# A change to a kernel

A Trainium2 kernel in raw Bass. Each change is traced through the code before it is run; then its result is given, and at the end why.

## The inputs

From the reference program:

~~~python
kernel_name = 'mk_adj_ffn_d1_adj_r2_1af256'
~~~

The reference program's inputs, by name, type and shape:

~~~text
x: float32 [8192, 128]
adj: float32 [8192, 8192]
L0_gnn_gcn_w: float32 [128, 128]
L0_gnn_gcn_b: float32 [128]
L0_gnn_ln_g: float32 [128]
L0_gnn_ln_b: float32 [128]
L0_gnn_w_in: float32 [128, 512]
L0_gnn_conv_w: float32 [256, 4]
L0_gnn_conv_b: float32 [256]
L0_gnn_w_xp: float32 [256, 40]
L0_gnn_w_dt: float32 [8, 256]
L0_gnn_b_dt: float32 [256]
L0_gnn_A_log: float32 [256, 16]
L0_gnn_D_skip: float32 [256]
L0_gnn_w_out: float32 [256, 128]
L0_ffn_W1: float32 [128, 512]
L0_ffn_b1: float32 [512]
L0_ffn_Wg: float32 [512, 8]
L0_ffn_bg: float32 [8]
L0_ffn_Wd: float32 [8, 512, 128]
L0_ffn_bd: float32 [8, 128]
~~~

## The kernel

This version passes the check below. Parts that the changes do not touch are left out, as marked.

~~~python
from contextlib import ExitStack
import concourse.bass as bass
from concourse import mybir
P = 128
T = 512
SLOTS = 16
GROUP = 2
RING = 4
BC_RING = 4
EPS = 1e-5
TAPS = 4
EXPERTS = 8
PICKS = 4
# ... lines 14 to 31 stand in the diff
F32R = mybir.dt.float32r
# ... lines 33 to 37 left out
COLS = {}
# ... lines 39 to 44 left out
def gnn_mamba_moe(nc, x_rows, x_cols, adj, vecs, consts, sel, gcn_w, w_in, w_xp, w_dt, w_out, W1, Wg, Wd, bd, out):
    J = x_rows.shape[1]
    N = x_cols.shape[1]
    TILES = N // T
    GROUPS = J // GROUP
    BLOCKS = T // P
    BATCHES = TILES - 4
    SPACE = EXPERTS * 2048
    assert TILES % 2 == 0 and TILES >= 6 and GROUPS % RING == 0 and GROUP * GROUPS == J
    with ExitStack() as ctx:
# ... lines 55 to 60 left out
        ident, center, mean = const_sb[:, 0, :], const_sb[:, 1, :], const_sb[:, 2, :]
        gcn_sb = sb("gcn_sb", [P, P])
        win_sb = sb("win_sb", [P, 4, P])
        w1_sb = sb("w1_sb", [P, 4, P])
        wxp_sb = sb("wxp_sb", [P, 2, P])
        wdt_sb = sb("wdt_sb", [40, 2, P])
# ... lines 67 to 70 left out
        eps_col = sb("eps_col", [P, 1])
        fold, bg_col = sb("fold", [P, EXPERTS]), sb("bg_col", [P, 1])
        nodes = sb("nodes", [P, J, P])
        ring = sb("ring", [P, RING, GROUP, T])
        front_a = sb("front_a", [P, T])
        front_b = sb("front_b", [P, T])
        conv_in = sb("conv_in", [P, 2, TAPS - 1 + T])
        z_sb = sb("z_sb", [P, 2, 2, T])
        u_sb = sb("u_sb", [P, 2, T])
        soft = sb("soft", [P, 2, T])
        dt_sb = sb("dt_sb", [P, 2, 2, T])
        dtu_sb = sb("dtu_sb", [P, 2, T])
        low_sb = sb("low_sb", [40, T])
        rows_sb = sb("rows_sb", [2 * SLOTS, T])
        bc_ring = sb("bc_ring", [P, BC_RING, 2, T])
        bc_dram = nc.dram_tensor("bc_dram", (2, SLOTS, 2, T), F32)
        decay = sb("decay", [P, 2, 2, T])
        hidden = sb("hidden", [P, 2, 2, T])
        h_c = sb("h_c", [P, 2, 2, T])
        state = sb("state", [P, 2, SLOTS])
        y_sum = sb("y_sum", [P, 2, T])
        y_gated = soft
        x_tile = sb("x_tile", [P, BLOCKS, P])
        xn_cols = soft[:, 0]
        H = sb("H", [P, 4, T])
# ... lines 96 to 151 left out
        ps_adj = bank("ps_adj")
        inject = bank("inject", 2)
        ps_f = bank("ps_f", 2)
        ps_y = bank("ps_y")
        ps_e = bank("ps_e", 2)
        x_flat = x_rows.rearrange("p j c -> (p j) c")
        def vec(name, j=0, n=1):
            first = COLS[name][0] + j
# ... lines 160 to 167 stand in the diff
            return (got[:, 0], got[:, 1], got_late[:, 0], got_late[:, 1], got[:, 0])[f]
        def experts_of(f):
# ... lines 170 to 177 stand in the diff
            return ap.unsqueeze(2).broadcast_to([P, EXPERTS, PICKS])
        def over_turns(ap):
            return ap.rearrange("p e m -> p (e m)").unsqueeze(1).broadcast_to([P, PICKS, EXPERTS * PICKS])
# ... lines 181 to 185 left out
        def sem(name, per=1):
# ... lines 187 to 191 left out
        ring_in = [sem(f"ring_in{r}") for r in range(RING)]
        adj_used = sem("adj_used", GROUPS)
# ... lines 194 to 197 left out
        node_sum, node_cen, node_sq, node_var, node_ready = (
            sem("node_sum"), sem("node_cen"), sem("node_sq"), sem("node_var"), sem("node_ready"))
        node_ln, node_rstd = sem("node_ln"), sem("node_rstd")
        agg_ready, gcn_done, gcn_ready = sem("agg_ready"), sem("gcn_done"), sem("gcn_ready")
        cen_done, sq_ready, var_done = sem("cen_done"), sem("sq_ready"), sem("var_done")
        ln_ready, rstd_ready, hn_ready = sem("ln_ready"), sem("rstd_ready"), sem("hn_ready")
        xz_done, xz_ready, tail_ready = sem("xz_done", 4), sem("xz_ready", 4), sem("tail_ready")
        conv_first, conv_step = sem("conv_first", 2), sem("conv_step", 2 * (TAPS - 1))
        u_ready, dbc_done = sem("u_ready"), sem("dbc_done")
        rows_ready, low_ready, rows_out = sem("rows_ready"), sem("low_ready"), sem("rows_out", 16)
        bc_in = [sem(f"bc_in{k}", 16 * SLOTS // BC_RING) for k in range(BC_RING)]
        dt_done, abs_ready, relu_ready, exp_ready, soft_ready, dt_ready, dtu_ready = (
            sem("dt_done", 2), sem("abs_ready", 2), sem("relu_ready", 2), sem("exp_ready", 2), sem("soft_ready", 2),
            sem("dt_ready"), sem("dtu_ready"))
        decay_ready, inject_ready, scan_ready = (
            sem("decay_ready", SLOTS), sem("inject_ready", SLOTS), sem("scan_ready", SLOTS))
        hc_ready, state_ready, y_step = sem("hc_ready", SLOTS), sem("state_ready", SLOTS), sem("y_step", SLOTS)
# ... lines 215 to 219 left out
        h_done, h_ready, logit_done = sem("h_done", 4), sem("h_ready", 4), sem("logit_done")
# ... lines 221 to 231 left out
        class Count:
            def __init__(self, eng, i):
                self.eng, self.i = eng, i
            def value(self, s, d, n):
                v = (self.i + d) * PER[s.name] + n
                return v if v > 0 else None
            def landed(self, pair, d, r):
                self.wait(pair[r], d, 16 * PICKS - 8 * PICKS * r)
            def wait(self, s, d, n):
                v = self.value(s, d, n)
                if v is not None:
# ... lines 243 to 262 stand in the diff
                return ((0, s + 1),) if mamba else ()
# ... lines 264 to 266 left out
        def _(sp):
            def small_weights():
                sp.wait_ge(pad_ready, 1)
# ... lines 270 to 295 left out
            def body(i, p, adjacency, front, mamba, ffn, scatter, batch, late):
                c = Count(sp, i)
                q = 1 - p
                if i == TILES - 2:
                    sp.wait_ge(adj_used, GROUPS * TILES)
                    sp.dma_start(wd_dense, Wd).then_inc(dense_in, 16)
# ... lines 302 to 312 stand in the diff
                        fill_first_blocks()
                    if i == 3 and s % 2 == 0:
                        expert_row(s // 2)
                    if s == 0 and i == 4:
                        sp.wait_ge(table_in, 16 * 2 * EXPERTS)
                        sp.wait_ge(part_step, 6)
                        sp.dma_start(wd_rows.ap()[:, 0:3, 4 * P:],
                                     bd_parts[:].bitcast(F32)).then_inc(part_in, 16)
                    if s == 9 and batch:
                        sp.wait_ge(zero_in, 16)
# ... lines 323 to 330 left out
                    if s == 13 and i == TILES - 1:
                        fill_behind_tails()
                        c.wait(scat_in, -1, 16 * BLOCKS)
                        sp.wait_ge(swept, 16 * EXPERTS)
# ... lines 335 to 337 left out
                        late_experts(0, -2)
# ... lines 339 to 345 stand in the diff
                            dma.wait_op(x1_ready, used, "sem-ge")
                        dma.then_inc(x_in, 16)
            def late_rows(f):
                sp.wait_ge(flush_step, 15 * f + 15)
                load_rows(rows_of(f), 2 + f, row_late[f])
            def late_experts(f, d):
                if d is not None:
                    Count(sp, BATCHES + f).wait(by_done, d, PICKS)
# ... lines 354 to 366 left out
        def _(pool):
# ... lines 368 to 381 left out
            def scatter_out(r, j):
                nc.gpsimd.indirect_dma_start(
# ... lines 384 to 390 stand in the diff
                for s in range(SLOTS):
                    if late and s in out_slots:
                        c.wait(o_ready, -5, PICKS + 1)
                    if scatter and s == 1:
# ... lines 395 to 399 left out
                    if fast and s in (6, 7):
                        c.wait(dest_step, -1, 5)
                        c.wait(xn_ready, -1, BLOCKS)
                        c.wait(id_step, -1, 1)
# ... lines 404 to 415 stand in the diff
                    if scatter and s in ((1, 2) if fast else (1, 2, 3, 4)):
# ... lines 417 to 431 left out
        def _(act):
# ... lines 433 to 437 left out
            for e in range(9):
# ... lines 439 to 444 left out
                if e:
                    act.wait_ge(node_var, e)
                    rstd = row_rstd[:, (e - 1) * part:e * part]
                    nc.scalar.activation(rstd, rstd, ACT.Ln, bias=eps_col[:, 0:1], scale=1.0 / P).then_inc(node_ln, 1)
                    act.wait_ge(node_ln, e)
                    nc.scalar.activation(rstd, rstd, ACT.Exp, scale=-0.5).then_inc(node_rstd, 1)
            act.wait_ge(weights_in, 16 * 10)
            nc.scalar.activation(negA[:].rearrange("p a b -> p (a b)"), vec("A_log", 0, 32), ACT.Exp
                                 ).then_inc(start_a, 1)
            act.wait_ge(start_p, 1)
            nc.scalar.copy(xz_bias[:], ps_y[:, 0, 0:4]).then_inc(start_a, 1)
            act.wait_ge(start_a, 2)
            act.wait_ge(start_v, 12)
# ... lines 458 to 515 stand in the diff
                                             ).then_inc(ln2_ready, 1)
                        c.wait(ln2_ready, -1, 1)
                        nc.scalar.activation(rstd2[:], rstd2[:], ACT.Exp, scale=-0.5).then_inc(rstd2_ready, 1)
                    if ffn and s == (2 if fast else 5):
                        c.wait(stat_step, -1, 2 * BLOCKS + 1)
                        for b in range(BLOCKS):
                            nc.scalar.activation(xn_rows[:, q, b], x1_rows[:, q, b], ACT.Identity,
                                                 bias=shift[:, b:b + 1], scale=rstd2[:, b:b + 1]).then_inc(xn_ready, 1)
                    if ffn and s == (3 if fast else 6):
# ... lines 525 to 574 stand in the diff
                        c.wait(bt_done, -4, 1)
                        c.wait(bh_done, -5, 4)
                        nc.scalar.copy(bt_sb[:], ps_e[:, 0]).then_inc(bt_ready, 1)
                    if front and s == f[11]:
                        c.wait(wout_done, 0, 0)
# ... lines 580 to 597 stand in the diff
                    if batch and s in ((6, 7) if fast else (11, 13)):
# ... lines 599 to 666 left out
        def _(dve):
# ... lines 668 to 789 left out
            def residual(c, q):
# ... lines 791 to 793 left out
                nc.vector.tensor_tensor(x1_rows[:, q], ps_y[:, 0].rearrange("p (b c) -> p b c", b=BLOCKS),
                                        x_tile[:], ALU.add).then_inc(x1_ready, 1)
# ... lines 796 to 802 left out
            def norm_shift(c):
                c.wait(rstd2_ready, -1, 1)
# ... lines 805 to 816 stand in the diff
                c.wait(gate_step, -1, 0)
                sums_of = ps_y[:, 0, 0:BLOCKS * EXPERTS].rearrange("p (b e) -> p b e", b=BLOCKS)
# ... lines 819 to 822 left out
            def probability(c, q):
                c.wait(gate_step, -1, 2)
                nc.vector.scalar_tensor_tensor(out=pick[:], in0=logit[:], scalar=0.0,
                                               in1=over_blocks(vec("desc", 0, EXPERTS)), op0=ALU.is_ge,
                                               op1=ALU.mult).then_inc(gate_step, 1)
# ... lines 828 to 835 left out
# ... lines 836 to 854 stand in the diff
# ... lines 855 to 859 left out
                    if batch and s == 1:
                        c.wait(dest_step, -2, 5)
                        c.wait(ctrl_step, -5, 10)
                        c.landed(row_in, -6, p)
                        c.landed(wd_in, -6, p)
                        control(c, -4, p, False)
                    if ffn and not fast and s == 3:
                        residual(c, q)
# ... lines 868 to 904 stand in the diff
                        logits_below_max(c)
                    if ffn and not fast and s == 14:
# ... lines 907 to 922 left out
                    if batch and s == (9 if fast else 15):
# ... lines 924 to 939 stand in the diff
                b, half = u // 2, u % 2
                dve.wait_ge(unit_done, u + 1)
                for n in range(4):
                    e = 4 * half + n
# ... lines 944 to 946 left out
                    if e == 1:
                        step = nc.vector.tensor_scalar_mul(odd_sum, src, w)
# ... lines 949 to 978 left out
        def _(pe):
            def product(dst, pairs):
                for n, (stationary, moving) in enumerate(pairs):
                    last = nc.tensor.matmul(dst, stationary, moving, start=(n == 0), stop=(n == len(pairs) - 1))
                return last
# ... lines 984 to 1015 left out
            def logit_parts():
                for k in range(4):
                    last = product(ps_y[P // 4 * k:P // 4 * (k + 1), 0], [(wg_sb[:, k], H[:, k])])
                last.then_inc(part_logits, 1)
            def logits():
                for b in range(BLOCKS):
                    last = product(ps_y[:, 0, b * EXPERTS:(b + 1) * EXPERTS],
                                   [(front_b[:, b * P:(b + 1) * P], fold[:])])
                last.then_inc(logit_done, 1)
            def logit_parts_of(c):
# ... lines 1026 to 1032 stand in the diff
                for s in range(SLOTS):
                    if ffn and s == 1 and i <= 4:
                        c.wait(y_ready, -1, 1)
# ... lines 1036 to 1065 stand in the diff
                        residual_product()
                    if ffn and s == (3 if fast else 5):
# ... lines 1068 to 1099 stand in the diff
                            logit_parts_of(c)
                        c.wait(cols_ready, -1, 1)
                        logits()
                    if batch and s == (5 if fast else 9):
                        c.landed(row_in, -4, p)
                        c.wait(h_ready, -1, 4)
# ... lines 1106 to 1201 left out
def kernel(**inputs):
# ... lines 1203 to 1207 left out
    x, adj = a["x"], a["adj"]
    N, D = x.shape
    J = N // P
# ... lines 1211 to 1220 left out
        first, n = COLS[name]
        vecs[:, first:first + n] = v
    eye = np.eye(P, dtype=np.float32)
    mean = np.full((P, P), 1.0 / P, np.float32)
# ... lines 1225 to 1230 left out
    for first in (0, 32, 64):
# ... lines 1232 to 1254 left out
~~~

## The check

Each version is built for the chip and then run in the instruction-level simulator with its race detector on. The run must end, and the outputs must be finite and agree with the reference within bounds. A version can fail by a data race, a semaphore race, a deadlock, NaN or inf, wrong values, a read of memory that it has not written, or a refusal by the build. The simulator fills memory that was never written with NaN and refuses most reads of bytes that still belong to an earlier tile.

## Change 1, to the kernel above

~~~diff
--- before.py
+++ after.py
@@ -14,18 +14,23 @@
 FLUSH = 5
 REC = 2 * P + 2
 OUT_SLOTS = (0, 10, 11, 12)
-EVEN = (2,) * SLOTS
 SHARE = (3, 3, 2, 3, 2, 2, 2, 1, 2, 2, 0, 3, 2, 3, 0, 2)
-MAIN = {-2: EVEN, -1: (0, 1, 1, 0, 0, 1, 0, 0, 5, 1, 0, 1, 1, 1, 1, 0),
-        0: (0, 0, 0, 0, 0, 0, 0, 3, 2, 2, 3, 2, 2, 3, 3, 3),
-        1: (0, 0, 0, 2, 2, 2, 2, 2, 2, 2, 2, 2, 2, 2, 2, 2),
-        2: (0, 0, 2, 2, 2, 2, 2, 2, 2, 2, 2, 2, 2, 2, 2, 2),
-        3: (0, 3, 2, 2, 2, 2, 2, 2, 2, 2, 2, 2, 2, 2, 2, 3)}
-LEAD = {0: (4, 3, 3, 3, 3, 3), 1: (4, 3, 2), 2: (3, 3), 3: (4,)}
-FRONT = {0: (7, 7, 7, 7, 8, 8, 9, 10, 11, 12, 12, 13, 14, 15, 15, 15),
-         1: (2, 2, 3, 3, 4, 5, 6, 7, 8, 9, 10, 11, 12, 13, 14, 15),
-         2: (2, 2, 3, 3, 4, 5, 6, 7, 8, 9, 10, 11, 12, 13, 14, 15),
-         3: (1, 1, 2, 3, 4, 5, 6, 7, 8, 9, 10, 11, 12, 13, 14, 15)}
+PLAN = {-3: ((0, 0, (1,) * SLOTS),),
+        -2: ((0, 16, (0, 1, 1, 0, 0, 1, 0, 0, 5, 1, 0, 1, 1, 1, 1, 1)),),
+        -1: ((0, 30, (2,)), (1, 0, (0, 1, 1, 1, 1, 1, 1, 1, 2, 1, 2, 1, 2, 2, 2, 2))),
+        0: ((1, 21, (3, 3, 3, 2)), (2, 0, (0, 0, 0, 0, 0, 0, 0, 0, 0, 1, 1, 1, 1, 2, 2, 2))),
+        1: ((2, 10, (4, 4, 4, 3, 4, 3)), (3, 0, (0, 0, 0, 0, 0, 0, 0, 2, 1, 2, 2, 2, 2, 2, 2, 2))),
+        2: ((3, 17, (4, 4, 4, 3)), (4, 0, (0, 0, 0, 0, 2, 2, 2, 2, 2, 2, 2, 2, 2, 2, 2, 2))),
+        3: ((4, 24, (4, 4)), (5, 0, (0, 0, 2, 2, 2, 2, 2, 2, 2, 2, 2, 2, 2, 2, 2, 2))),
+        4: ((5, 28, (4,)), (6, 0, (0, 3, 2, 3, 2, 2, 2, 1, 2, 2, 0, 3, 2, 3, 0, 2))),
+        5: ((6, 29, (3,)), (7, 0, (0, 3, 2, 3, 2, 2, 2, 1, 2, 2, 1, 3, 2, 3, 0, 2))),
+        6: ((7, 30, (2,)), (8, 0, (1, 3, 2, 3, 2, 2, 2, 1, 2, 2, 1, 3, 2, 3, 1, 2)))}
+FRONT = {-1: (1, 1, 2, 3, 4, 4, 5, 6, 8, 9, 10, 11, 12, 13, 14, 15),
+         0: (4, 4, 5, 6, 7, 7, 8, 9, 11, 12, 12, 13, 14, 15, 15, 15),
+         1: (7, 7, 8, 8, 9, 9, 10, 11, 12, 13, 13, 14, 14, 15, 15, 15),
+         2: (5, 5, 6, 6, 7, 7, 8, 9, 10, 11, 11, 12, 13, 14, 15, 15),
+         3: (3, 3, 4, 4, 5, 5, 6, 7, 8, 9, 10, 11, 12, 13, 14, 15),
+         4: (1, 1, 2, 3, 4, 5, 6, 7, 8, 9, 10, 11, 12, 13, 14, 15)}
 ALU = mybir.AluOpType
 ACT = mybir.ActivationFunctionType
 F32 = mybir.dt.float32
@@ -160,8 +165,8 @@
             return vec_sb[:, first:first + n]
         def scratch(e, n):
             return (hidden, h_c)[e].rearrange("p a b n -> p (a b n)")[:, 0:n * P].rearrange("p (j d) -> p j d", d=P)
-        def h_bank(k):
-            return (ps_e[:, 0], ps_e[:, 1], ps_y[:, 0], ps_f[:, 1])[k]
+        def h_bank(k, late):
+            return (ps_e[:, 0], ps_e[:, 1], ps_y[:, 0], ps_e[:, 0] if late else ps_f[:, 1])[k]
         def lane_of(f):
             return ((front_a, H3, ps_f), (bt_sb, H2, ps_e))[f % 2]
         def rows_of(f):
@@ -170,8 +175,12 @@
             return (wd_ring[:, 0], wd_ring[:, 1], wd_late, wd_ring[:, 0], wd_ring[:, 1])[f]
         def dense_bank(n):
             return (ps_adj[:, 0], inject[:, 0], inject[:, 1], ps_y[:, 0])[n]
-        def over_halves(ap):
-            return ap.unsqueeze(1).broadcast_to([P, 2, T])
+        def over_halves(ap, w):
+            return ap[:, 0:w].unsqueeze(1).broadcast_to([P, 2, w])
+        def width(m):
+            return T // 2 if m < 2 else T
+        def columns_of(m):
+            return slice(T // 2, T) if m == 1 else slice(0, width(m))
         def over_experts(ap):
             return ap.unsqueeze(2).broadcast_to([P, BLOCKS, EXPERTS])
         def over_picks(ap):
@@ -243,20 +252,18 @@
                     self.eng.wait_ge(s, v)
         def stages(i):
             live = lambda k: 0 <= k < TILES
-            return dict(adjacency=live(i + 2), front=live(i + 1), mamba=live(i), ffn=live(i - 1), scatter=live(i - 2),
+            step = lambda m: 0 <= m <= TILES
+            return dict(adjacency=step(i + 3), front=step(i + 2), mamba=step(i + 1), ffn=live(i - 1), scatter=live(i - 2),
                         batch=0 <= i - 4 < BATCHES, late=0 <= i - 5 < BATCHES)
         def bodies(eng, body):
-            for i in range(-2, TILES):
+            for i in range(-3, TILES):
                 body(i, i % 2, **stages(i))
         def groups_at(i, s):
-            found, tile = [], i + 1
-            for table in (LEAD, MAIN):
-                counts = table.get(i, () if table is LEAD else SHARE)
-                if 0 <= tile < TILES and counts:
-                    first = GROUPS - sum(counts) if table is LEAD else 0
+            found = []
+            for tile, first, counts in PLAN.get(i, ((i + 2, 0, SHARE),)):
+                if tile < TILES:
                     at = first + sum(counts[:s])
                     found += [(tile, g) for g in range(at, at + (counts[s] if s < len(counts) else 0))]
-                tile += 1
             return found
         def next_state(s, mamba, front):
             if s + 1 < SLOTS:
@@ -302,11 +309,19 @@
                     sp.dma_start(bd_cells, bd[0:BLOCKS * EXPERTS].rearrange("p b c -> p (b c)")).then_inc(dense_in, 16)
                 for s in range(SLOTS):
                     for tile, g in groups_at(i, s):
-                        dma = sp.dma_start(ring[:, g % RING], adj[tile, g])
-                        used = tile * GROUPS + g - RING + 1
-                        if used > 0:
-                            dma.wait_op(adj_used, used, "sem-ge")
-                        dma.then_inc(ring_in[g % RING], 16)
+                        if tile == 0:
+                            half, pair = g // (GROUPS // 2), 2 * (g % (GROUPS // 2))
+                            part = ring[:, g % RING].rearrange("p a (b n) -> p (a b) n", b=2)
+                            for n in range(2):
+                                dma = sp.dma_start(part[:, GROUP * n:GROUP * (n + 1)],
+                                                   adj[0, pair + n, :, :, half * T // 2:(half + 1) * T // 2])
+                                if g >= RING:
+                                    dma.wait_op(adj_used, g - RING + 1, "sem-ge")
+                                dma.then_inc(ring_in[g % RING], 16)
+                        else:
+                            dma = sp.dma_start(ring[:, g % RING], adj[tile, g])
+                            dma.wait_op(adj_used, tile * GROUPS + g - RING + 1, "sem-ge")
+                            dma.then_inc(ring_in[g % RING], 16)
                         if (tile, g) == (0, RING - 1):
                             small_weights()
                     if i == 1 and s == 0:
@@ -339,7 +354,7 @@
                         late_experts(1, -2)
                         late_rows(2)
                         late_experts(2, None)
-                    if s == (8 if ffn and not front else SLOTS - 1) and mamba:
+                    if s == (8 if ffn and not front else SLOTS - 1) and i >= 0:
                         used = c.value(x1_ready, 0, 0)
                         dma = sp.dma_start(x_tile[:], x_flat[i * T:(i + 1) * T, :].rearrange("(b p) c -> p b c", p=P))
                         if used is not None:
@@ -384,7 +399,7 @@
                     out=out, out_offset=bass.IndirectOffsetOnAxis(ap=out_at[:, r, j:j + 1], axis=0),
                     in_=o_sb[:, r, j], in_offset=None, bounds_check=N - 1, oob_is_err=False).then_inc(out_in[r], 16)
             def body(i, p, adjacency, front, mamba, ffn, scatter, batch, late):
-                c = Count(pool, i)
+                c, st, w = Count(pool, i), Count(pool, i + 1), width(i + 1)
                 q = 1 - p
                 fast = ffn and not front
                 out_slots = (0, 3, 4, 5) if fast else OUT_SLOTS
@@ -404,12 +419,12 @@
                         for b in (2 * s - 12, 2 * s - 11):
                             scatter_rows(q, b)
                     if mamba:
-                        c.wait(scan_ready, 0, s + 1)
+                        st.wait(scan_ready, 0, s + 1)
                         for d, t in next_state(s, mamba, front):
-                            c.wait(inject_ready, d, t + 1)
-                        c.wait(y_step, 0, s - 1)
-                        nc.gpsimd.tensor_tensor(h_c[:, s % 2], hidden[:, s % 2],
-                                                over_halves(bc_ring[:, s % BC_RING, 1]), ALU.mult
+                            st.wait(inject_ready, d, t + 1)
+                        st.wait(y_step, 0, s - 1)
+                        nc.gpsimd.tensor_tensor(h_c[:, s % 2, :, 0:w], hidden[:, s % 2, :, 0:w],
+                                                over_halves(bc_ring[:, s % BC_RING, 1], w), ALU.mult
                                                 ).then_inc(hc_ready, 1)
                     if late and s in out_slots:
                         scatter_out(q, out_slots.index(s))
@@ -458,58 +473,63 @@
             def logit_columns(c, front):
                 c.wait(part_logits, -1, 1)
                 if front:
-                    c.wait(hn_ready, 1, 1)
+                    c.wait(hn_ready, 2, 1)
                 nc.scalar.activation(front_b[:], ps_y[:, 0], ACT.Identity, bias=bg_col[:, 0:1]).then_inc(cols_ready, 1)
             def body(i, p, adjacency, front, mamba, ffn, scatter, batch, late):
-                c = Count(act, i)
+                c, st = Count(act, i), Count(act, i + 1)
                 q = 1 - p
                 fast = ffn and not front
+                last, w = width(i + 1), width(i + 2)
+                z_of = z_sb[:, max(i + 1, 0) % 2, :, columns_of(i + 2)]
                 f = FRONT.get(i, range(SLOTS))
                 def keep_state(s):
-                    for d, t, live in ((0, s - 1, mamba), (-1, SLOTS - 1, ffn)):
+                    for d, t, live in ((0, s - 1, mamba), (-1, SLOTS - 1, mamba and i >= 0)):
                         if live and (t >= 0 if d == 0 else s == 0):
-                            c.wait(scan_ready, d, t + 1)
-                            nc.scalar.copy(state[:, :, t:t + 1], hidden[:, t % 2, :, T - 1:T]).then_inc(state_ready, 1)
+                            end = width(i + 1 + d)
+                            st.wait(scan_ready, d, t + 1)
+                            nc.scalar.copy(state[:, :, t:t + 1], hidden[:, t % 2, :, end - 1:end]).then_inc(state_ready, 1)
                 def exp_decay(s):
                     for d, t in next_state(s, mamba, front):
-                        c.wait(dt_ready, d, 1)
-                        c.wait(scan_ready, d, t - 1)
+                        n = width(i + 1 + d)
+                        st.wait(dt_ready, d, 1)
+                        st.wait(scan_ready, d, t - 1)
                         for h in range(2):
-                            exp = nc.scalar.activation(decay[:, t % 2, h], dt_sb[:, p if d == 0 else q, h], ACT.Exp,
+                            exp = nc.scalar.activation(decay[:, t % 2, h, 0:n], dt_sb[:, q if d == 0 else p, h, 0:n], ACT.Exp,
                                                        scale=negA[:, h, t:t + 1])
                         exp.then_inc(decay_ready, 1)
                 def fetch_rows(s):
-                    for d, t in ((0, s + 2), (1, s + 2 - SLOTS)):
-                        if (mamba if d == 0 else front) and 0 <= t < SLOTS:
+                    for d, t in ((0, s + 2), (1, s + (4 if i == -2 else 2) - SLOTS)):
+                        if (mamba if d == 0 else front) and 0 <= t < (SLOTS if d == 0 else 2):
+                            n = width(i + 1 + d)
                             if t == 0:
-                                c.wait(rows_out, d, 16)
-                            c.wait(hc_ready, d, t - BC_RING + 1)
-                            act.dma_start(bc_ring[:, t % BC_RING],
-                                          bc_dram.ap()[p if d == 0 else q, t:t + 1].broadcast_to([P, 2, T])
+                                st.wait(rows_out, d, 16)
+                            st.wait(hc_ready, d, t - BC_RING + 1)
+                            act.dma_start(bc_ring[:, t % BC_RING, :, 0:n],
+                                          bc_dram.ap()[q if d == 0 else p, t:t + 1, :, 0:n].broadcast_to([P, 2, n])
                                           ).then_inc(bc_in[t % BC_RING], 16)
                 for s in range(SLOTS):
                     keep_state(s)
                     fetch_rows(s)
-                    ahead = (i in FRONT or fast) and s < SLOTS - 1
+                    ahead = (i in FRONT and mamba or fast) and s < SLOTS - 1
                     if ahead:
                         exp_decay(s)
                     if front and s == f[0]:
-                        c.wait(adj_used, 1, GROUPS)
-                        c.wait(xz_done, 1, 0)
-                        nc.scalar.copy(front_a[:], ps_adj[:, 0]).then_inc(agg_ready, 1)
+                        act.wait_ge(adj_used, GROUPS // 2 if i == -2 else GROUPS * (i + 2))
+                        st.wait(xz_done, 1, 0)
+                        nc.scalar.copy(front_a[:, 0:w], ps_adj[:, 0, 0:w]).then_inc(agg_ready, 1)
                     if front and s == f[1]:
-                        c.wait(gcn_done, 1, 1)
+                        st.wait(gcn_done, 1, 1)
                         c.wait(logit_done, -2, 1)
-                        nc.scalar.activation(front_b[:], ps_f[:, 0], ACT.Relu, bias=vec("gcn_b")
+                        nc.scalar.activation(front_b[:, 0:w], ps_f[:, 0, 0:w], ACT.Relu, bias=vec("gcn_b")
                                              ).then_inc(gcn_ready, 1)
                     if front and s == f[2]:
-                        c.wait(cen_done, 1, 1)
-                        nc.scalar.activation(front_a[:], ps_f[:, 0], ACT.Square).then_inc(sq_ready, 1)
+                        st.wait(cen_done, 1, 1)
+                        nc.scalar.activation(front_a[:, 0:w], ps_f[:, 0, 0:w], ACT.Square).then_inc(sq_ready, 1)
                     if front and s == f[3]:
-                        c.wait(var_done, 1, 1)
-                        nc.scalar.activation(front_b[:], ps_f[:, 1], ACT.Ln, bias=eps_col[:, 0:1]).then_inc(ln_ready, 1)
-                        c.wait(ln_ready, 1, 1)
-                        nc.scalar.activation(front_b[:], front_b[:], ACT.Exp, scale=-0.5).then_inc(rstd_ready, 1)
+                        st.wait(var_done, 1, 1)
+                        nc.scalar.activation(front_b[:, 0:w], ps_f[:, 1, 0:w], ACT.Ln, bias=eps_col[:, 0:1]).then_inc(ln_ready, 1)
+                        st.wait(ln_ready, 1, 1)
+                        nc.scalar.activation(front_b[:, 0:w], front_b[:, 0:w], ACT.Exp, scale=-0.5).then_inc(rstd_ready, 1)
                     if ffn and s == (2 if fast else 4):
                         c.wait(stat_step, -1, 2 * BLOCKS)
                         nc.scalar.activation(rstd2[:], moments[:, :, 1], ACT.Ln, bias=eps_col[:, 0:1]
@@ -525,50 +545,51 @@
                         c.wait(xt_done, -1, 1)
                         nc.scalar.copy(xn_cols, ps_y[:, 0]).then_inc(xt_ready, 1)
                     if front and s == f[6]:
-                        c.wait(conv_step, 1, 0)
-                        nc.scalar.copy(conv_in[:, :, 0:TAPS - 1], conv_in[:, :, T:T + TAPS - 1]
+                        st.wait(conv_step, 1, 0)
+                        nc.scalar.copy(conv_in[:, :, 0:TAPS - 1], conv_in[:, :, last:last + TAPS - 1]
                                        ).then_inc(tail_ready, 1)
-                        c.wait(tail_ready, 1, 1)
+                        st.wait(tail_ready, 1, 1)
                         for h in range(2):
-                            c.wait(xz_done, 1, h + 1)
-                            nc.scalar.activation(conv_in[:, h, TAPS - 1:], ps_f[:, h], ACT.Identity,
+                            st.wait(xz_done, 1, h + 1)
+                            nc.scalar.activation(conv_in[:, h, TAPS - 1:TAPS - 1 + w], ps_f[:, h, 0:w], ACT.Identity,
                                                  bias=xz_bias[:, h:h + 1]).then_inc(xz_ready, 1)
                     if front and s == f[7]:
-                        c.wait(y_step, 0, 1)
+                        st.wait(y_step, 0, 1)
                         for h in range(2):
-                            c.wait(xz_ready, 1, h + 1)
-                            nc.scalar.activation(u_sb[:, h], conv_in[:, h, 0:T], ACT.Identity,
+                            st.wait(xz_ready, 1, h + 1)
+                            nc.scalar.activation(u_sb[:, h, 0:w], conv_in[:, h, 0:w], ACT.Identity,
                                                  bias=vec("conv_b", h), scale=vec("conv_w", TAPS * h)
                                                  ).then_inc(conv_first, 1)
                     if front and s == f[7]:
                         c.wait(y_ready, -1, 1)
                         for h in range(2):
-                            c.wait(xz_done, 1, h + 3)
-                            nc.scalar.activation(z_sb[:, q, h], ps_f[:, h], ACT.Identity,
+                            st.wait(xz_done, 1, h + 3)
+                            nc.scalar.activation(z_of[:, h], ps_f[:, h, 0:w], ACT.Identity,
                                                  bias=xz_bias[:, h + 2:h + 3]).then_inc(xz_ready, 1)
                     middle = not ahead and (s in (8, 11, 13))
                     if middle:
                         exp_decay(s)
                     if front and s == f[8]:
-                        c.wait(conv_step, 1, 2 * (TAPS - 1))
-                        nc.scalar.activation(u_sb[:], u_sb[:], ACT.Silu).then_inc(u_ready, 1)
-                        c.wait(xz_ready, 1, 4)
-                        nc.scalar.activation(z_sb[:, q], z_sb[:, q], ACT.Silu)
+                        st.wait(conv_step, 1, 2 * (TAPS - 1))
+                        nc.scalar.activation(u_sb[:, :, 0:w], u_sb[:, :, 0:w], ACT.Silu).then_inc(u_ready, 1)
+                        st.wait(xz_ready, 1, 4)
+                        nc.scalar.activation(z_of, z_of, ACT.Silu)
                     if ffn and s == (4 if fast else 8):
-                        for k in range(4) if fast else (3, 0, 1, 2):
-                            c.wait(h_done, -1, k + 1 if fast else 4)
-                            nc.scalar.activation(H[:, k], h_bank(k), ACT.Gelu, bias=vec("b1", k)
+                        for k in range(4) if fast or f[7] > 7 else (3, 0, 1, 2):
+                            c.wait(h_done, -1, k + 1 if fast or f[7] > 7 else 4)
+                            nc.scalar.activation(H[:, k], h_bank(k, f[7] > 7), ACT.Gelu, bias=vec("b1", k)
                                                  ).then_inc(h_ready, 1)
                     if front and s == f[8] or ffn and s == (4 if fast else 8):
                         act.preload_act_table_set(EXP_LN_SET)
                     if front and s == f[9]:
-                        c.wait(dbc_done, 1, 1)
-                        c.wait(rows_out, 1, 0)
-                        nc.scalar.copy(rows_sb[:], ps_f[96:128, 0]).then_inc(rows_ready, 1)
-                        c.wait(dt_done, 1, 0)
-                        nc.scalar.copy(low_sb[:], ps_f[0:40, 0]).then_inc(low_ready, 1)
-                        c.wait(rows_ready, 1, 1)
-                        act.dma_start(bc_dram.ap()[q].rearrange("s h n -> h s n"), rows_sb[:]).then_inc(rows_out, 16)
+                        st.wait(dbc_done, 1, 1)
+                        st.wait(rows_out, 1, 0)
+                        nc.scalar.copy(rows_sb[:, 0:w], ps_f[96:128, 0, 0:w]).then_inc(rows_ready, 1)
+                        st.wait(dt_done, 1, 0)
+                        nc.scalar.copy(low_sb[:, 0:w], ps_f[0:40, 0, 0:w]).then_inc(low_ready, 1)
+                        st.wait(rows_ready, 1, 1)
+                        act.dma_start(bc_dram.ap()[p, :, :, 0:w].rearrange("s h n -> h s n"), rows_sb[:, 0:w]
+                                      ).then_inc(rows_out, 16)
                     if ffn and fast and s == 5:
                         logit_columns(c, front)
                     if batch and s == (5 if fast else 10):
@@ -580,18 +601,18 @@
                         if ffn:
                             c.wait(h_done, -1, 4)
                         for h in range(2):
-                            c.wait(dt_done, 1, h + 1)
-                            nc.scalar.activation(soft[:, h], ps_f[:, 1 - h], ACT.Abs, bias=vec("b_dt", h)
+                            st.wait(dt_done, 1, h + 1)
+                            nc.scalar.activation(soft[:, h, 0:w], ps_f[:, 1 - h, 0:w], ACT.Abs, bias=vec("b_dt", h)
                                                  ).then_inc(abs_ready, 1)
-                            nc.scalar.activation(dt_sb[:, q, h], ps_f[:, 1 - h], ACT.Relu, bias=vec("b_dt", h)
+                            nc.scalar.activation(dt_sb[:, p, h, 0:w], ps_f[:, 1 - h, 0:w], ACT.Relu, bias=vec("b_dt", h)
                                                  ).then_inc(relu_ready, 1)
                     if front and s == f[12]:
                         for h in range(2):
-                            c.wait(abs_ready, 1, h + 1)
-                            nc.scalar.activation(soft[:, h], soft[:, h], ACT.Exp, scale=-1.0).then_inc(exp_ready, 1)
+                            st.wait(abs_ready, 1, h + 1)
+                            nc.scalar.activation(soft[:, h, 0:w], soft[:, h, 0:w], ACT.Exp, scale=-1.0).then_inc(exp_ready, 1)
                         for h in range(2):
-                            c.wait(exp_ready, 1, h + 1)
-                            nc.scalar.activation(soft[:, h], soft[:, h], ACT.Ln, bias=1.0).then_inc(soft_ready, 1)
+                            st.wait(exp_ready, 1, h + 1)
+                            nc.scalar.activation(soft[:, h, 0:w], soft[:, h, 0:w], ACT.Ln, bias=1.0).then_inc(soft_ready, 1)
                     if ffn and s == (6 if fast else 13):
                         c.wait(gate_step, -1, 2)
                         nc.scalar.activation(expo[:], logit[:], ACT.Exp).then_inc(expo_ready, 1)
@@ -805,12 +826,15 @@
                 c.wait(xn_ready, -2, BLOCKS)
                 nc.vector.scalar_tensor_tensor(out=shift[:], in0=moments[:, :, 0], scalar=-1.0, in1=rstd2[:],
                                                op0=ALU.mult, op1=ALU.mult).then_inc(stat_step, 1)
+            def last_state(m):
+                t, cols, st = SLOTS - 1, columns_of(m), Count(dve, m)
+                st.wait(hc_ready, 0, t + 1)
+                st.wait(y_step, 0, t)
+                nc.vector.tensor_tensor(y_sum[:, :, cols], y_sum[:, :, cols], h_c[:, t % 2, :, 0:width(m)], ALU.add
+                                        ).then_inc(y_step, 1)
             def gated(c, q):
-                t = SLOTS - 1
-                c.wait(hc_ready, -1, t + 1)
-                c.wait(y_step, -1, t)
-                nc.vector.tensor_tensor(y_sum[:], y_sum[:], h_c[:, t % 2], ALU.add).then_inc(y_step, 1)
-                c.wait(y_step, -1, SLOTS)
+                last_state(c.i)
+                c.wait(y_step, 0, SLOTS)
                 nc.vector.tensor_tensor(y_gated[:], y_sum[:], z_sb[:, q], ALU.mult).then_inc(y_ready, 1)
             def logits_below_max(c):
                 c.wait(logit_done, -1, 1)
@@ -836,19 +860,20 @@
                 nc.vector.tensor_tensor(pick_bf[:], over_blocks(vec("desc", 0, EXPERTS)),
                                         over_experts(top[:, 1]), ALU.is_equal).then_inc(gate_step, 1)
             def body(i, p, adjacency, front, mamba, ffn, scatter, batch, late):
-                c = Count(dve, i)
+                c, st, w, ahead = Count(dve, i), Count(dve, i + 1), width(i + 1), width(i + 2)
+                cols = columns_of(i + 1)
                 q = 1 - p
                 fast = ffn and not front
                 f = FRONT.get(i, range(SLOTS))
                 for s in range(SLOTS):
                     if mamba:
-                        c.wait(decay_ready, 0, s + 1)
-                        c.wait(inject_ready, 0, s + 1)
-                        c.wait(hc_ready, 0, s - 1)
-                        c.wait(state_ready, 0, s - 1)
+                        st.wait(decay_ready, 0, s + 1)
+                        st.wait(inject_ready, 0, s + 1)
+                        st.wait(hc_ready, 0, s - 1)
+                        st.wait(state_ready, 0, s - 1)
                         for h in range(2):
-                            scan = nc.vector.tensor_tensor_scan(hidden[:, s % 2, h], decay[:, s % 2, h],
-                                                                inject[:, h], state[:, h, s:s + 1],
+                            scan = nc.vector.tensor_tensor_scan(hidden[:, s % 2, h, 0:w], decay[:, s % 2, h, 0:w],
+                                                                inject[:, h, 0:w], state[:, h, s:s + 1],
                                                                 ALU.mult, ALU.add)
                         scan.then_inc(scan_ready, 1)
                     if scatter and s == 0:
@@ -868,37 +893,41 @@
                     if ffn and not fast and s == 4:
                         norm_shift(c)
                     if front and s == f[4]:
-                        c.wait(rstd_ready, 1, 1)
-                        nc.vector.tensor_tensor(front_a[:], ps_f[:, 0], front_b[:], ALU.mult).then_inc(hn_ready, 1)
+                        st.wait(rstd_ready, 1, 1)
+                        nc.vector.tensor_tensor(front_a[:, 0:ahead], ps_f[:, 0, 0:ahead], front_b[:, 0:ahead], ALU.mult).then_inc(hn_ready, 1)
                     if front and s == f[13]:
-                        c.wait(soft_ready, 1, 2)
-                        c.wait(relu_ready, 1, 2)
-                        nc.vector.tensor_tensor(dt_sb[:, q], dt_sb[:, q], soft[:], ALU.add).then_inc(dt_ready, 1)
+                        st.wait(soft_ready, 1, 2)
+                        st.wait(relu_ready, 1, 2)
+                        nc.vector.tensor_tensor(dt_sb[:, p, :, 0:ahead], dt_sb[:, p, :, 0:ahead], soft[:, :, 0:ahead],
+                                                ALU.add).then_inc(dt_ready, 1)
+                    if i == 0 and s == 0:
+                        last_state(0)
                     if ffn and s == 0:
                         gated(c, q)
                     if mamba and s == 1:
-                        c.wait(hc_ready, 0, 1)
-                        c.wait(u_ready, 0, 1)
+                        st.wait(hc_ready, 0, 1)
+                        st.wait(u_ready, 0, 1)
                         c.wait(y_ready, 0, 0)
                         for h in range(2):
                             step = nc.vector.scalar_tensor_tensor(
-                                out=y_sum[:, h], in0=u_sb[:, h], scalar=vec("D", h), in1=h_c[:, 0, h],
+                                out=y_sum[:, h, cols], in0=u_sb[:, h, 0:w], scalar=vec("D", h), in1=h_c[:, 0, h, 0:w],
                                 op0=ALU.mult, op1=ALU.add)
                         step.then_inc(y_step, 1)
                     if mamba and s > 1:
-                        c.wait(hc_ready, 0, s)
-                        c.wait(y_step, 0, s - 1)
-                        nc.vector.tensor_tensor(y_sum[:], y_sum[:], h_c[:, (s - 1) % 2], ALU.add).then_inc(y_step, 1)
+                        st.wait(hc_ready, 0, s)
+                        st.wait(y_step, 0, s - 1)
+                        nc.vector.tensor_tensor(y_sum[:, :, cols], y_sum[:, :, cols], h_c[:, (s - 1) % 2, :, 0:w], ALU.add
+                                                ).then_inc(y_step, 1)
                     if front and s == f[7]:
                         for k in range(1, TAPS):
                             for h in range(2):
                                 if k == 1:
-                                    c.wait(conv_first, 1, h + 1)
+                                    st.wait(conv_first, 1, h + 1)
                                 else:
-                                    c.wait(conv_step, 1, 2 * (k - 2) + h + 1)
+                                    st.wait(conv_step, 1, 2 * (k - 2) + h + 1)
                                 nc.vector.scalar_tensor_tensor(
-                                    out=u_sb[:, h], in0=conv_in[:, h, k:k + T], scalar=vec("conv_w", TAPS * h + k),
-                                    in1=u_sb[:, h], op0=ALU.mult, op1=ALU.add).then_inc(conv_step, 1)
+                                    out=u_sb[:, h, 0:ahead], in0=conv_in[:, h, k:k + ahead],
+                                    scalar=vec("conv_w", TAPS * h + k), in1=u_sb[:, h, 0:ahead], op0=ALU.mult, op1=ALU.add).then_inc(conv_step, 1)
                     if fast and s == 1:
                         norm_shift(c)
                     if ffn and s == (5 if fast else 12):
@@ -924,16 +953,18 @@
                         c.landed(row_in, -4, p)
                         finish(c, -4, p, got[:, p], ps_e[:, 1])
                     if front and s == f[15]:
-                        c.wait(inject_ready, 0, SLOTS)
-                        c.wait(dt_ready, 1, 1)
-                        c.wait(u_ready, 1, 1)
-                        nc.vector.tensor_tensor(dtu_sb[:], dt_sb[:, q], u_sb[:], ALU.mult
+                        st.wait(inject_ready, 0, SLOTS)
+                        st.wait(dt_ready, 1, 1)
+                        st.wait(u_ready, 1, 1)
+                        nc.vector.tensor_tensor(dtu_sb[:, :, 0:ahead], dt_sb[:, p, :, 0:ahead], u_sb[:, :, 0:ahead], ALU.mult
                                                 ).then_inc(dtu_ready, 1)
                     for d, t in next_state(s, mamba, front):
-                        c.wait(dtu_ready, d, 1)
-                        c.wait(bc_in[t % BC_RING], d, 16 * (t // BC_RING + 1))
-                        c.wait(scan_ready, d, t)
-                        nc.vector.tensor_tensor(inject[:], dtu_sb[:], over_halves(bc_ring[:, t % BC_RING, 0]),
+                        n = width(i + 1 + d)
+                        st.wait(dtu_ready, d, 1)
+                        st.wait(bc_in[t % BC_RING], d, 16 * (t // BC_RING + 1))
+                        st.wait(scan_ready, d, t)
+                        nc.vector.tensor_tensor(inject[:, :, 0:n], dtu_sb[:, :, 0:n],
+                                                over_halves(bc_ring[:, t % BC_RING, 0], n),
                                                 ALU.mult).then_inc(inject_ready, 1)
             bodies(dve, body)
             def combine(u):
@@ -1026,7 +1057,7 @@
                 c.wait(h_ready, -1, 4)
                 logit_parts()
             def body(i, p, adjacency, front, mamba, ffn, scatter, batch, late):
-                c = Count(pe, i)
+                c, st, w = Count(pe, i), Count(pe, i + 1), width(i + 2)
                 q = 1 - p
                 fast = ffn and not front
                 f = FRONT.get(i, range(SLOTS))
@@ -1036,30 +1067,40 @@
                         c.wait(dest_step, -1, 0)
                         residual_product()
                     for tile, g in groups_at(i, s):
-                        if (tile, g) == (0, GROUPS // 4):
+                        if (tile, g) == (0, GROUPS // 8):
                             bias_product()
                         if g == 0 and tile > 0:
-                            pe.wait_ge(agg_ready, tile)
-                        pe.wait_ge(ring_in[g % RING], (tile * (GROUPS // RING) + g // RING + 1) * 16)
-                        if tile == 0 and g % (GROUPS // 8) == 0:
-                            pe.wait_ge(node_ready, g // (GROUPS // 8) + 1)
-                        for m in (GROUP * g, GROUP * g + 1):
-                            last = nc.tensor.matmul(ps_adj[:, 0], nodes[:, m], ring[:, g % RING, m % GROUP],
-                                                    start=(m == 0), stop=(m == J - 1))
+                            pe.wait_ge(agg_ready, tile + 1)
+                        if (tile, g) == (0, GROUPS // 2):
+                            pe.wait_ge(agg_ready, 1)
+                        landed = tile * (GROUPS // RING) + g // RING + 1
+                        pe.wait_ge(ring_in[g % RING], 16 * (landed + min(landed, GROUPS // RING)))
+                        if tile == 0 and g < GROUPS // 2 and g % 2 == 0:
+                            pe.wait_ge(node_ready, g // 2 + 1)
+                        if tile == 0:
+                            first = 2 * GROUP * (g % (GROUPS // 2))
+                            part = ring[:, g % RING].rearrange("p a (b n) -> p (a b) n", b=2)
+                            for m in range(2 * GROUP):
+                                last = nc.tensor.matmul(ps_adj[:, 0, 0:T // 2], nodes[:, first + m], part[:, m],
+                                                        start=(first + m == 0), stop=(first + m == J - 1))
+                        else:
+                            for m in (GROUP * g, GROUP * g + 1):
+                                last = nc.tensor.matmul(ps_adj[:, 0], nodes[:, m], ring[:, g % RING, m % GROUP],
+                                                        start=(m == 0), stop=(m == J - 1))
                         last.then_inc(adj_used, 1)
                     if front and s == f[0]:
-                        if i == -1:
+                        if i == -2:
                             pe.wait_ge(start_a, 2)
                             pe.wait_ge(start_v, 12)
-                        c.wait(agg_ready, 1, 1)
-                        c.wait(dt_ready, 1, 0)
-                        product(ps_f[:, 0], [(gcn_sb[:], front_a[:])]).then_inc(gcn_done, 1)
+                        st.wait(agg_ready, 1, 1)
+                        st.wait(dt_ready, 1, 0)
+                        product(ps_f[:, 0, 0:w], [(gcn_sb[:], front_a[:, 0:w])]).then_inc(gcn_done, 1)
                     if front and s == f[1]:
-                        c.wait(gcn_ready, 1, 1)
-                        product(ps_f[:, 0], [(center, front_b[:])]).then_inc(cen_done, 1)
+                        st.wait(gcn_ready, 1, 1)
+                        product(ps_f[:, 0, 0:w], [(center, front_b[:, 0:w])]).then_inc(cen_done, 1)
                     if front and s == f[2]:
-                        c.wait(sq_ready, 1, 1)
-                        product(ps_f[:, 1], [(mean, front_a[:])]).then_inc(var_done, 1)
+                        st.wait(sq_ready, 1, 1)
+                        product(ps_f[:, 1, 0:w], [(mean, front_a[:, 0:w])]).then_inc(var_done, 1)
                     if ffn and s == 2 and i > 4:
                         c.wait(y_ready, -1, 1)
                         c.wait(dest_step, -1, 0)
@@ -1068,32 +1109,34 @@
                         c.wait(xn_ready, -1, BLOCKS)
                         token_columns(q)
                     if front and s == f[5]:
-                        c.wait(hn_ready, 1, 1)
+                        st.wait(hn_ready, 1, 1)
                         for k in range(2):
-                            product(ps_f[:, k], [(win_sb[:, k], front_a[:])]).then_inc(xz_done, 1)
+                            product(ps_f[:, k, 0:w], [(win_sb[:, k], front_a[:, 0:w])]).then_inc(xz_done, 1)
                     if front and s == f[6]:
                         for k in range(2):
-                            c.wait(xz_ready, 1, k + 1)
-                            product(ps_f[:, k], [(win_sb[:, 2 + k], front_a[:])]).then_inc(xz_done, 1)
+                            st.wait(xz_ready, 1, k + 1)
+                            product(ps_f[:, k, 0:w], [(win_sb[:, 2 + k], front_a[:, 0:w])]).then_inc(xz_done, 1)
                     if ffn and s == (4 if fast else 7):
                         c.wait(xt_ready, -1, 1)
                         c.wait(bh_ready, -5, 4)
                         c.wait(o_ready, -5, PICKS + 1)
                         for k in range(4):
-                            if k == 3:
-                                c.wait(xz_ready, 1 if front else 0, 4 if front else 0)
-                            product(h_bank(k), [(w1_sb[:, k], xn_cols)]).then_inc(h_done, 1)
+                            if k == 3 and f[7] > 7:
+                                c.wait(h_ready, -1, 1)
+                            elif k == 3:
+                                st.wait(xz_ready, 1 if front else 0, 4 if front else 0)
+                            product(h_bank(k, f[7] > 7), [(w1_sb[:, k], xn_cols)]).then_inc(h_done, 1)
                     if front and s == f[8]:
-                        c.wait(u_ready, 1, 1)
-                        product(ps_f[:, 0], [(wxp_sb[:, h], u_sb[:, h]) for h in range(2)]
+                        st.wait(u_ready, 1, 1)
+                        product(ps_f[:, 0, 0:w], [(wxp_sb[:, h], u_sb[:, h, 0:w]) for h in range(2)]
                                 ).then_inc(dbc_done, 1)
                     if front and s == f[9]:
-                        c.wait(low_ready, 1, 1)
+                        st.wait(low_ready, 1, 1)
                         if ffn:
                             c.wait(h_ready, -1, 1)
-                        c.wait(rows_ready, 1, 1)
+                        st.wait(rows_ready, 1, 1)
                         for h in range(2):
-                            product(ps_f[:, 1 - h], [(wdt_sb[32 * h:32 * h + 8, h], low_sb[32 * h:32 * h + 8])]
+                            product(ps_f[:, 1 - h, 0:w], [(wdt_sb[32 * h:32 * h + 8, h], low_sb[32 * h:32 * h + 8, 0:w])]
                                     ).then_inc(dt_done, 1)
                     if ffn and s == (5 if fast else 11):
                         if fast:
~~~

### Trace

1. The diff, in order.
- Tables: `EVEN`, `MAIN` and `LEAD` give way to `PLAN`; `FRONT` gets new rows for -1 to 4.
- Helpers: `h_bank(k, late)` moves bank 3 to `ps_e[:, 0]` when late. `over_halves`, `width` and `columns_of` cut widths.
- `stages`, `bodies`, `groups_at`: iteration i runs mamba step m = i+1 and front step m = i+2, from i = -3. Steps 0 and 1 are the halves of tile 0.
- SP: tile 0's ring slots are filled by two half-column DMAs each. The `x_tile` load starts at i >= 0.
- Pool: `h_c` is cut to w and counted by `st`.
- ACT: front and state work use `st` and widths; the Gelu order and bank depend on `f[7] > 7`.
- DVE: `last_state` is split from `gated`; widths change.
- PE: half products for tile 0, new `agg_ready` and `ring_in` thresholds, and a new wait on `h_ready` before k = 3.

2. Does `PLAN` deliver each group once? `SHARE` sums to 32, so GROUPS is taken as 32.
- Tile 0: 16, then 14 from 16, then 2 from 30.
- Tile 1: 21, then 11 from 21. Tile 2: 10, then 22 from 10. Tile 3: 17, then 15.
- Tile 4: 24, then 8. Tile 5: 28, then 4. Tile 6: 29, then 3. Tile 7: 30, then 2. Tile 8: 32.
- From i = 7, `SHARE` serves tile i+2.

Every total is 32, so the plan is complete.

3. Do the ring counts hold? For tile 0, two DMAs add 32 per group to `ring_in[g % RING]`. The wait is `16 * (landed + min(landed, GROUPS // RING))`: g = 0 gives 32, g = 31 gives 256, and tile 1 g = 0 (landed 9) gives 272. Each wait needs everything issued on that slot so far, which suits the Trainium skill's DMA page: only the full increment says that the data landed. A refill waits for `adj_used` at g-3, so the old slot has been consumed. For g = 16, half = 1 and pair = 0; part columns 0 to 3 match nodes 0 to 3. Closed.

4. Are the halves of tile 0 separated in `ps_adj`? Group 16 waits `agg_ready` 1. ACT issues that copy at i = -2, s = 0 after `adj_used` 16. Tile 1 g = 0, at i = -1, s = 1, waits `agg_ready` 2, supplied by ACT at s = 1 after `adj_used` 32, whose groups 30 and 31 stand at PE s = 0. Later tiles wait tile+1, one copy for each step. The order holds.

5. Does the node prefix still match? Previously `node_ready` advanced every 4 groups of 2 nodes; now it advances every 2 groups of 4 nodes. Both cover 8 nodes, and `bias_product` at g = 4 keeps its position in nodes. Closed.

6. Is the first convolution history written? At i = -2, `last = width(-1)` = 256, so ACT copies `conv_in[:, :, 256:259]`, where the old code read 512:515. The initialisation of `conv_in` is in lines left out, so this cannot be decided here.

7. Do step counts line up? `st.i` = i+1, so d = 1 names m = i+2. `c.wait(hn_ready, 2, 1)` gives i+3, also the count through m = i+2. `y_sum` gets columns 0:256 at i = -1 and 256:512 at i = 0. `last_state(0)` completes the first half at i = 0, and `gated` at i = 1 handles m = 1. `z_of` places m = 0 and m = 1 in the two halves of `z_sb` slot 0. Closed on the printed lines.

8. Can the late bank bring a cycle? Late holds where `f[7] > 7`. Row 0 has f[7] = 9, but at i = 0 `ffn=live(i - 1)` is false. Row 1 is `(7, 7, 8, 8, 9, 9, 10, 11, ...)`: f[0] = f[1] = 7, f[2] = f[3] = 8, f[7] = 11. At i = 1, `ffn` is live for tile 0 and front is live for m = 3, so this is the first use.

9. PE at i = 1, s = 7. Tile 3 g = 0 waits `agg_ready` 4, which ACT gives at s = 7 by f[0]. Then the gcn product (f[0]) and centre product (f[1]) run, and ACT's f[1] at s = 7 answers between them. Next comes `if ffn and s == (4 if fast else 7)`: k = 0, 1, 2 fill `ps_e[:, 0]`, `ps_e[:, 1]` and `ps_y[:, 0]`. At k = 3, `c.wait(h_ready, -1, 1)` has value (1-1)*4+1 = 1. The first `h_ready` increment is the Gelu on k = 0. PE cannot reach its s = 8 instructions before that.

10. ACT at i = 1, s = 8. In program order, `s == f[2]` waits `cen_done` (given at PE s = 7) and squares into `front_a`. Then `s == f[3]` runs `st.wait(var_done, 1, 1)`, value (2+1)+1 = 4. Steps 0, 1 and 2 gave 3. The fourth is `product(ps_f[:, 1, 0:w], [(mean, front_a[:, 0:w])]).then_inc(var_done, 1)`, issued under PE `s == f[2]`, that is s = 8. The Gelu block `ffn and s == 8` stands after the f[3] block in ACT's body.

11. Could either queue pass the block? PE's s = 8 variance product stands behind the blocked k = 3 matmul. The Trainium skill's TensorE page allows only LDWEIGHTS to be pulled ahead; MATMULs stay in program order. The PSUM page calls ScalarE's queue strict FIFO, so the Gelu cannot pass the Ln. Nor does any other printed line increment `h_ready` or `var_done`. PE waits for the Gelu, the Gelu stands behind the Ln, and the Ln waits for PE: a closed cycle.

12. Does row 2 repeat it? Its f[2] = f[3] = 6, so PE issues the variance at s = 6, ahead of the h products. Its f[6] = 8 waits for two `xz_done`, issued at PE s = 7 before the h products. This cycle does not arise there. Rows 3 and 4 have f[7] = 7 and 6, so the late bank is off.

13. Weighing. The ring, half-width products and step counts close. The convolution history rests on an unseen initialisation. The cycle between `h_ready` and `var_done` at i = 1, slots 7 and 8, is certain on every schedule, because both queues are in order. The forecast is a deadlock, reached as a halt in the simulator.

Verdict before the run: it deadlocks (chance of passing: 4 in 100).

### Result

The version deadlocked.

~~~text
DeadlockException: Deadlock detected!
simulate(): machine quiescent with 50 timeline(s) still parked — deadlock:
  core 0 I-13957: parked on SemWait { wait: SyncWait { sync_type: semaphore, id: 182, ant_name: Some("h_ready"), wait_mode: sem_ge_imm, wait_value: Some(1), wait_reg: None }, receive_overhead_ns: 29 }
  core 0 I-199: parked on SemWait { wait: SyncWait { sync_type: semaphore, id: 113, ant_name: Some("adj_used"), wait_mode: sem_ge_imm, wait_value: Some(99), wait_reg: None }, receive_overhead_ns: 0 }
  core 0 I-2922: parked on SemWait { wait: SyncWait { sync_type: semaphore, id: 165, ant_name: Some("inject_ready"), wait_mode: sem_ge_imm, wait_value: Some(43), wait_reg: None }, receive_overhead_ns: 8 }
[cut]
~~~

## Trying a fix

Step 11 holds: I-13957, parked on `h_ready` at 1, is the TensorE wait before k = 3 at i = 1. Row 1 of `FRONT` sets it off with f[2] = 8; a repair must issue the variance product before the h products of slot 7. The message is cut.

~~~diff
--- before.py
+++ after.py
@@ -28,5 +28,5 @@
 FRONT = {-1: (1, 1, 2, 3, 4, 4, 5, 6, 8, 9, 10, 11, 12, 13, 14, 15),
          0: (4, 4, 5, 6, 7, 7, 8, 9, 11, 12, 12, 13, 14, 15, 15, 15),
-         1: (7, 7, 8, 8, 9, 9, 10, 11, 12, 13, 13, 14, 14, 15, 15, 15),
+         1: (7, 7, 7, 8, 9, 9, 10, 11, 12, 13, 13, 14, 14, 15, 15, 15),
          2: (5, 5, 6, 6, 7, 7, 8, 9, 10, 11, 11, 12, 13, 14, 15, 15),
          3: (3, 3, 4, 4, 5, 5, 6, 7, 8, 9, 10, 11, 12, 13, 14, 15),
~~~

With f[2] = 7 the square follows the centre product in slot 7 and the variance product precedes the h products. At slot 8 the Ln then finds `var_done` 4 and the Gelu can free k = 3. `ps_f` stays guarded by the same waits. Row 2 already issues the variance before the h products. The remaining risk is a fault hidden behind the deadlock in later iterations, where half-width state meets unseen lines. Chance of passing: 84 in 100.

The patched version passed the check.

The pass confirms that f[2] = 7 removes the cycle, in the simulator; the patched version was not run on a chip. It cures the fault: the variance product moves into slot 7, while the half steps, the late bank and the `h_ready` wait stay. What it gives up is that the h products now queue behind that product. By the code, f[3] = 9 alone would also break the cycle, untested: the Gelu at slot 8 would then stand ahead of the Ln. So the sentence before the run that a repair must issue the variance product before the h products was too strict.

## Why change 1 failed

The deciding rule is that of a cyclic wait between two in-order queues. The waits come from the code, and the order from the Trainium skill's TensorE and PSUM pages, as step 11 applies them. Before the change no wait on `h_ready` stood between the h products, and the rows used while `ffn` was live had f[2] and f[3] of at most 3, well before slot 7. A chip would hang too; not run.

The trace in hindsight. Steps 9 to 11 decided it, and they hold.

Step 12 is false where it says "Rows 3 and 4 have f[7] = 7 and 6": row 4 is `(1, 1, 2, 3, 4, 5, 6, 7, ...)`, so f[7] = 7 in both. Since `f[7] > 7` still fails, the late bank stays off and the conclusion stands.

Step 6 rested on left-out lines, the initialisation of `conv_in`. The patched version differs from the failing one in a single number and keeps the 256:259 copy, so the doubt is settled for the simulator. The same pass covers row 2, which step 12 cleared and the repair left alone.

To carry over. When a change makes one engine wait for another, walk both engines' program order as far as the instruction that releases the wait, for every row of the schedule table, and check that no earlier wait on the releasing engine needs, directly or through another engine, work queued behind the blocked one.
